# A change to a kernel

A Trainium2 kernel in raw Bass. Each change is traced through the code before it is run; then its result is given, and at the end why.

## The inputs

From the reference program:

~~~python
kernel_name = 'mk_gnn_preln_d1_gnn_r8_e1dc40'
_drawn_inputs = setup_inputs
def setup_inputs(seed: int=0):
    np.random.seed(seed)
    _w = jnp.asarray
    def _rec_inputs():
        import jax
        import jax.numpy as jnp
        _gk = jax.random.key(seed)
        x = -0.000202 + 1 * jax.random.normal(jax.random.fold_in(_gk, 1), (12500, 128), jnp.float32)
        src = jax.random.randint(jax.random.fold_in(_gk, 2), (200000,), 0, 12500, jnp.int32)
        dst = jax.random.randint(jax.random.fold_in(_gk, 3), (200000,), 0, 12500, jnp.int32)
        _o = jnp.argsort(dst, stable=True)
        src = src[_o]
        dst = dst[_o]
        edge_attr_128 = -8.16379e-05 + 0.999858 * jax.random.normal(jax.random.fold_in(_gk, 12), (200000, 128), jnp.float32)
        edge_weight = jax.random.uniform(jax.random.fold_in(_gk, 13), (200000,), jnp.float32, 0.0, 0.999998)
        return (x, src, dst, edge_attr_128, edge_weight)
    x, src, dst, edge_attr_128, edge_weight = _rec_inputs()
    def _L0_gnn_setup():
        import jax, jax.numpy as jnp
        import numpy as np
        N_NODES = 6250
        N_EDGES = 100000
        D = 128
        EPS = 1e-12
        key = jax.random.key(seed)
        ks = jax.random.split(key, 12)
        s = 1.0 / np.sqrt(D)
        return {'node_features': jax.random.normal(ks[0], (N_NODES, D), jnp.float32), 'edge_features': jax.random.normal(ks[1], (N_EDGES, D), jnp.float32), 'src': jax.random.randint(ks[2], (N_EDGES,), 0, N_NODES, jnp.int32), 'dst': jax.random.randint(ks[3], (N_EDGES,), 0, N_NODES, jnp.int32), 'edge_weight_raw': jax.random.uniform(ks[4], (N_EDGES,), jnp.float32), 'W_pool': jax.random.normal(ks[5], (D, D), jnp.float32) * s, 'b_pool': jnp.zeros((D,), jnp.float32), 'W1_self': jax.random.normal(ks[6], (D, D), jnp.float32) * s, 'W1_neigh': jax.random.normal(ks[7], (D, D), jnp.float32) * s, 'b1': jnp.zeros((D,), jnp.float32), 'W2_self': jax.random.normal(ks[8], (D, D), jnp.float32) * s, 'W2_neigh': jax.random.normal(ks[9], (D, D), jnp.float32) * s, 'b2': jnp.zeros((D,), jnp.float32)}
    _L0_gnn_all = _L0_gnn_setup()
    _L0_gnn_in = {k: v for k, v in _L0_gnn_all.items() if k in ('W_pool', 'b_pool', 'W1_self', 'W1_neigh', 'b1', 'W2_self', 'W2_neigh', 'b2')}
    del _L0_gnn_all
    return {'x': x, 'src': src, 'dst': dst, 'edge_attr_128': edge_attr_128, 'edge_weight': edge_weight, 'L0_gnn_W_pool': _L0_gnn_in['W_pool'], 'L0_gnn_b_pool': _L0_gnn_in['b_pool'], 'L0_gnn_W1_self': _L0_gnn_in['W1_self'], 'L0_gnn_W1_neigh': _L0_gnn_in['W1_neigh'], 'L0_gnn_b1': _L0_gnn_in['b1'], 'L0_gnn_W2_self': _L0_gnn_in['W2_self'], 'L0_gnn_W2_neigh': _L0_gnn_in['W2_neigh'], 'L0_gnn_b2': _L0_gnn_in['b2']}
def setup_inputs(seed=0):
    import zlib
    import numpy as np
    out = dict(_drawn_inputs(seed))
    spreads = {'L0_gnn_b_pool': (0.0, 0.8), 'L0_gnn_b1': (0.0, 0.8), 'L0_gnn_b2': (0.0, 0.1)}
    factors = {'edge_weight': 8.0, 'L0_gnn_W_pool': 8.0, 'L0_gnn_W1_neigh': 8.0, 'L0_gnn_W2_neigh': 8.0}
    for name, (base, spread) in spreads.items():
        noise = np.random.default_rng([zlib.crc32(name.encode()), seed]).standard_normal(out[name].shape)
        drawn = base * np.exp(spread * noise) if base else spread * noise
        out[name] = jnp.asarray(drawn.astype(out[name].dtype))
    for name, factor in factors.items():
        out[name] = (out[name] * factor).astype(out[name].dtype)
    return out
~~~

## The kernel

This version passes the check below. Parts that the changes do not touch are left out, as marked.

~~~python
from contextlib import ExitStack
import concourse.bass as bass
from concourse import mybir
P = 128
D = 128
N = 12500
E = 200000
NT = 98
NP = NT * P
TS = 1563
EP = TS * P
T = 16
NB = (TS + T - 1) // T
GT = 4
NGR = (NT + GT - 1) // GT
NG = 16
NX = 16
NS = 3
RW = D + 1
NRS = 3
K = 88
LOADS = [1, 1, 2, 4, 5, 6, 6]
NGX = NGR + K // GT
# ... lines 24 to 33 stand in the diff
NHOT = 4
def quad_steps(u):
    phase, t, n = QUADS[u]
    t = (t + n + 25) // 4 * 4
    while t % 16 == 8 or phase == 0 and any(t + i in XAT for i in range(4)):
        t += 4
    return range(t, t + 4)
def quad_mul(u):
    return QUADS[u][0] * TS + quad_steps(u)[-1] + 1
PICKS = {(phase, t + j * n // NJ): [] for phase, t, n in QUADS for j in range(NJ)}
# ... lines 44 to 85 stand in the diff
    return XAT[t] if t in XAT else K + AT[t]
NEG = -1.0e38
TINY = 1e-12
ALU = mybir.AluOpType
ACT = mybir.ActivationFunctionType
F32 = mybir.dt.float32
BF16 = mybir.dt.bfloat16
I32 = mybir.dt.int32
TWO = 0x40000000
U8 = mybir.dt.uint8
def tiles_of(g):
    if g >= NGR:
        return range(NGR * GT + (g - NGR) * GT, NGR * GT + (g - NGR + 1) * GT)
    return range(g * GT, min(g * GT + GT, NT))
# ... lines 100 to 109 stand in the diff
assert max(OWN) + AHEAD < TS and OWN_FIRST > len(SPLIT) + AHEAD
def own_groups(b):
    return [g for g in range(3 * b, 3 * b + 3) if 0 <= g < NGR]
def own_load_block(g):
# ... lines 114 to 120 stand in the diff
    scan2 = nc.dram_tensor("scan2", (EP, D), F32).ap()
    own1tab = nc.dram_tensor("own1_tab", (NP, D), F32).ap()
    owntab = nc.dram_tensor("own_tab", (NP, D), F32).ap()
    codes = nc.dram_tensor("codes", (QN, 8 * P), BF16).ap()
    with ExitStack() as ctx:
        def sb(name, shape, dt=F32):
            return ctx.enter_context(nc.sbuf_tensor(name, shape, dt))
        def ps(name, shape, dt=F32):
            return ctx.enter_context(nc.psum_tensor(name, shape, dt))
        def sem(name):
            return ctx.enter_context(nc.semaphore(name))
# ... lines 132 to 140 stand in the diff
        TMP = S[:, NS - 1, :, :].rearrange("p t d -> p (t d)")[:, 0:TS]
        SRC = sb("SRC", [P, TS], I32)
        nh, nl = T * NT, T * P
        CP = sb("CP", [P, nh + nl])
        CUR = CP[:, 0:TS].bitcast(I32)
        PRV = CP[:, nh:nh + TS].bitcast(I32)
        HI = CP[:, 0:nh].bitcast(BF16).rearrange("p (k n t) -> p k n t", k=4, t=8)
        LO = CP[:, nh:nh + nl].bitcast(BF16).rearrange("p (k n t) -> p k n t", k=4, t=8)
        EW = sb("EW", [P, TS])
        M = sb("M", [P, TS])
        C = sb("C", [P, TS])
        WS = sb("WS", [P, TS])
        HL = sb("HL", [P, TS + 1])
        HB = HL[:, :].bitcast(BF16)[:, 0:TS]
        LB = HL[:, :].bitcast(BF16)[:, TS + 1:2 * TS + 1]
# ... lines 156 to 162 left out
        at = [0]
        def part(*shape):
# ... lines 165 to 167 left out
            at[0] += n
            assert at[0] <= K * D
            v = U[:, at[0] - n:at[0]]
# ... lines 171 to 175 left out
        LU = (K * D - at[0]) // (GT * P // 2) * GT
        LOU = U[:, at[0]:at[0] + LU * P // 2].bitcast(BF16).rearrange("p (n d) -> p n d", d=D)
# ... lines 178 to 192 left out
        qi = sb("qi", [P, 1], I32)
# ... lines 194 to 196 left out
        q = sb("q", [P, 1], I32)
        ac = sb("ac", [P, 1])
        eqf = sb("eqf", [P, 1])
        dg = S[:, NS - 1, :, :].rearrange("p t d -> p (t d)")[:, TS:TS + 2 * P].rearrange("p (k n) -> p k n", k=2)
# ... lines 201 to 205 left out
        iot = scr[:, :].bitcast(I32)
# ... lines 207 to 217 left out
        eidx = sb("eidx", [P, NT], I32)
# ... lines 219 to 225 left out
        ki = rn[:, :].bitcast(I32)
# ... lines 227 to 229 left out
        pR = [ps(f"pR{i}", [P, 512]) for i in range(2)]
# ... lines 231 to 243 left out
        s_st = sem("s_st")
        s_norm = sem("s_norm")
        s_tp = sem("s_tp")
        s_h0 = sem("s_h0")
        s_pm = sem("s_pm")
        s_feat = sem("s_feat")
        s_fst = [sem(f"s_fst{i}") for i in range(3)]
        s_v = sem("s_v")
        s_dg = sem("s_dg")
        s_bc = sem("s_bc")
# ... lines 254 to 263 stand in the diff
        s_ws = sem("s_ws")
        s_hl = sem("s_hl")
        s_m = sem("s_m")
        s_c = sem("s_c")
        s_sst = [sem(f"s_sst{i}") for i in range(NS)]
        s_oh = sem("s_oh")
        s_hist = sem("s_hist")
        s_hc = sem("s_hc")
        s_cum = sem("s_cum")
        s_e = sem("s_e")
# ... lines 274 to 291 left out
        s_hst = [sem(f"s_hst{i}") for i in range(3)]
        s_qt = sem("s_qt")
        s_qh = sem("s_qh")
        s_qp = sem("s_qp")
        s_qc = sem("s_qc")
        s_x2 = [sem(f"s_xx{i}") for i in range(3)]
        s_y = sem("s_y")
        s_si = [sem(f"s_si{i}") for i in range(2)]
        s_o2 = sem("s_o2")
        s_od = sem("s_od")
        s_ac = sem("s_ac")
        s_pq = sem("s_pq")
        s_qi = sem("s_qi")
# ... lines 305 to 311 stand in the diff
        def rows(tab, g):
            n = len(tiles_of(g))
            return tab[g * GT * P:(g * GT + n) * P, :].rearrange("(j p) d -> p j d", p=P)
        def uses(slot, n, of):
            return len(range(slot, of, n))
        def all_done(eng, sems, of, times=1):
            for i, s in enumerate(sems):
                eng.wait_ge(s, 16 * uses(i, len(sems), of) * times)
        def arrived(eng, sems, i, of=0, times=1):
            n = len(sems)
            eng.wait_ge(sems[i % n], 16 * (times * uses(i % n, n, of) + i // n + 1))
        iota2 = pC[:, :].bitcast(BF16).rearrange("p (n t) -> p n t", t=8)
        def bank(g):
            return g % 2 if g < NGR else 0
        def low_tile(phase, j):
            if phase == 0:
                return LO1[:, j, :]
            return LOU[:, j, :] if j < LU else LOH[:, j - LU, :]
        def third(phase, g, k):
            r = tiles_of(g)
            a, c = r[0], r[-1] + 1
            if k < 2:
                return AB[:, a:c, k, :]
# ... lines 335 to 340 stand in the diff
            second = (pR[0], pC)[QUADS[u][0]]
            return (pM[0][:, :, :].rearrange("p a b -> p (a b)"), second[:, :])[u % 2]
        def sources(phase):
            return (pR[1], pH)[phase][:, :]
        def raw(g):
            if g >= NGR:
                return XR[:, (g - NGR) * GT:(g - NGR + 1) * GT, :]
            return A[:, g * GT:g * GT + len(tiles_of(g)), :]
        def in_quad(bank, n):
            return bank[:, 0:n * P].rearrange("p (k n) -> p k n", k=n)
        def turned(g):
            return F[:, g % 3, :, :] if g >= NGR else raw(g)
        def projected(g):
            return raw(g) if g >= NGR else F[:, g % 3, 0:len(tiles_of(g)), :]
        def raw_arrived(eng, g):
            if g >= NGR:
                for i in range((g - NGR) * GT, (g - NGR + 1) * GT):
# ... lines 358 to 371 stand in the diff
            def load_x(g):
                sp.dma_start(X[:, g % 3, 0:len(tiles_of(g)), :], rows(x, g)).then_inc(s_x2[g % 3], 16)
            sp.dma_start(SRC[:, 0:K], src[:, 0:K]).then_inc(s_srcx, 16)
            g = 0
            for i, n in enumerate(LOADS):
                a, c = g * GT, min((g + n) * GT, NT)
                sp.dma_start(A[:, a:c, :], x[a * P:c * P, :].rearrange("(j p) d -> p j d", p=P)).then_inc(s_x[i], 16)
                g += n
                if i == 1:
                    sp.dma_start(W[:, 0, :], w_pool).then_inc(s_w, 16)
                    sp.dma_start(BB[:, :], b_pool.rearrange("(a d) -> a d", a=1).to_broadcast([P, D])).then_inc(s_bb, 16)
                if i == 3:
                    sp.dma_start(SRC[:, K:TS], src[:, K:TS]).then_inc(s_src, 16)
# ... lines 385 to 391 stand in the diff
            for i, w in enumerate((w1s, w1n, w2s, w2n)):
                sp.dma_start(W[:, i + 1, :], w).then_inc(s_b, 16)
            for g in range(NGR):
                sp.wait_ge(s_feat, g + 1)
# ... lines 396 to 418 stand in the diff
                    if (phase, b) in SOURCES:
                        load_sources(SOURCES[phase, b])
                    if phase == 0:
                        for g in own_groups(b - 3):
                            load_feat(g)
                        for g in own_groups(b - 1):
                            store_own1(g)
                    if phase:
                        for g in range(NGR):
                            if b == own_load_block(g):
# ... lines 429 to 438 stand in the diff
                    sp.dma_start(tab[:, r[0]:r[-1] + 1, :], SR[phase][:, b % NS, 0:len(r), 0:w])\
                        .then_inc(s_sst[b % NS], 16)
            def load_nodes(g):
                if g >= 3:
                    sp.wait_ge(s_qt, g - 2)
                sp.dma_start(RST[:, g % 3, 0:len(tiles_of(g)), :], rows(htab, g)).then_inc(s_ring[g % 3], 16)
            def store_own(g):
                sp.wait_ge(s_qc, g + 1)
                sp.dma_start(rows(owntab, g), F[:, g % 3, 0:len(tiles_of(g)), :]).then_inc(s_os[g % 3], 16)
            def load_own(g):
                sp.dma_start(RST[:, g % 3, 0:len(tiles_of(g)), :], rows(owntab, g)).then_inc(s_ring[g % 3], 16)
            def load_sources(u):
                phase = QUADS[u][0]
                if phase == 0:
                    sp.wait_ge(s_mul, max(t for t, i in XAT.items() if i * D < NT * P // 2 + 8 * P) + 1)
                else:
                    sp.wait_ge(s_hist, NB)
# ... lines 456 to 464 left out
            def load_feat(g):
# ... lines 466 to 468 left out
                sp.dma_start(raw(g), rows(feat, g)).then_inc(s_ring[g % 3], 16)
            def load_own1(g):
                if g >= 3:
                    sp.wait_ge(s_rst, g - 2)
                sp.dma_start(X[:, g % 3, 0:len(tiles_of(g)), :], rows(own1tab, g)).then_inc(s_ring[g % 3], 16)
# ... lines 474 to 477 left out
            for g in range(NGR):
                sp.wait_ge(s_hn, g + 1)
                sp.dma_start(rows(htab, g), A[:, g * GT:g * GT + len(tiles_of(g)), :])\
                    .then_inc(s_hst[g % 3], 16)
# ... lines 482 to 484 left out
            all_done(sp, s_os, NGR, 2)
# ... lines 486 to 489 left out
            for g in range(NGR):
                sp.wait_ge(s_y, g + 1)
                sp.dma_start(rows(out, g), F[:, g % 3, 0:len(tiles_of(g)), :]).then_inc(s_ost[g % 3], 16)
# ... lines 493 to 495 left out
            all_done(sp, s_ost, NGR)
        @block.gpsimd
        def _(pool):
# ... lines 499 to 503 left out
            pool.iota(qi[:, :], pattern=[[0, 1]], base=-1, channel_multiplier=TS).then_inc(s_cst, 1)
# ... lines 505 to 509 left out
            def gather(dst, table, idx, s):
                pool.indirect_dma_start(out=dst, out_offset=None, in_=table,
                                        in_offset=bass.IndirectOffsetOnAxis(ap=idx, axis=0)).then_inc(s, 16)
            def edge_phase(phase):
                table = (feat, htab)[phase]
                for t in [t for ph, t in GORD if ph == phase]:
                    n = slot_of(phase, t)
                    if n >= NG:
                        ph, before = GORD[n - NG]
                        pool.wait_ge(s_mul, ph * TS + before + 1)
                    c = column(t)
                    gather(G[:, n % NG, :], table, SRC[:, c:c + 1], s_g[n % NG])
            def fix_runs(phase):
                tab = (scan1, scan2)[phase]
                w = (RW, D)[phase]
                all_done(pool, s_sst, NB, phase + 1)
                if phase == 0:
                    pool.wait_ge(s_q, 1)
                gather(FR[:, 0:w], tab, q[:, 0:1], s_fg)
                pool.wait_ge(s_ff, phase + 1)
                pool.indirect_dma_start(out=tab, out_offset=bass.IndirectOffsetOnAxis(ap=q[:, 0:1], axis=0),
                                        in_=FR[:, 0:w], in_offset=None).then_inc(s_fs, 16)
                pool.wait_ge(s_fs, 16 * (phase + 1))
            def node_rows(phase):
                tab = (scan1, scan2)[phase]
# ... lines 535 to 537 left out
                for j in range(NT):
# ... lines 539 to 543 left out
                    gather(NR[:, g % NRS, j % GT, 0:w], tab, eidx[:, j:j + 1], s_n[j % (NRS * GT)])
            pool.wait_ge(s_srcx, 16)
            for t, i in XAT.items():
# ... lines 547 to 550 left out
            all_done(pool, s_fst, NGR)
# ... lines 552 to 554 left out
            all_done(pool, s_hst, NGR)
# ... lines 556 to 559 left out
        def _(act):
            def deviation(g):
                r = tiles_of(g)
# ... lines 563 to 565 left out
            def normalise(g):
                act.wait_ge(s_st, g + 1)
                for j in tiles_of(g):
# ... lines 569 to 573 left out
                act.activation(projected(g), projected(g), ACT.Relu).then_inc(s_feat, 1)
            act.wait_ge(s_v, 1)
            for i in range(NGR + 3):
                if i < NGR:
                    deviation(i)
                if 0 <= i - 1 < NGR:
                    normalise(i - 1)
                if 0 <= i - 3 < NGR:
                    rectify(i - 3)
# ... lines 583 to 616 stand in the diff
                else:
                    arrived(act, s_g, n)
                    v = G[:, n % NG, :]
                if t % 4 == 0 and (phase or t >= 8):
                    act.wait_ge(s_cmb, phase * TS + max(t - 4, 0))
                act.activation(scaled(t), v, ACT.Copy, scale=EW[:, t:t + 1]).then_inc(s_mul, 1)
                if (phase, t) in TAKEN:
                    u = TAKEN[phase, t]
# ... lines 625 to 638 stand in the diff
                    arrived(act, s_sst, b - NS)
                act.activation(S[:, b % NS, 0:len(r), D], WS[:, r[0]:r[-1] + 1], ACT.Copy).then_inc(s_wc, 1)
                if b == 1:
                    act.activation(HB[:, :], PRV, ACT.Copy)
                    act.activation(LB[:, :], CUR, ACT.Copy).then_inc(s_hl, 1)
                if 0 <= b - 1 < NGX - NGR:
                    deviation(NGR + b - 1)
                if 0 <= b - 2 < NGX - NGR:
                    normalise(NGR + b - 2)
                if 0 <= b - 5 < NGX - NGR:
                    rectify(NGR + b - 5)
            for g in range(NGR):
                r = tiles_of(g)
# ... lines 652 to 656 left out
                act.wait_ge(s_ssq, g + 1)
                act.activation(nr[:, r[0]:r[-1] + 1], ss[:, r[0]:r[-1] + 1], ACT.Sqrt).then_inc(s_nsq, 1)
                act.wait_ge(s_rn, g + 1)
                for j in r:
                    ins = act.activation(A[:, j, :], RST[:, g % 3, j % GT, :], ACT.Relu,
                                         scale=rn[:, j:j + 1])
                ins.then_inc(s_hn, 1)
            act.wait_ge(s_nt, NGR)
            all_done(act, s_hst, NGR)
# ... lines 666 to 671 stand in the diff
                            n = len(tiles_of(g))
                            act.wait_ge(s_qt, g + 1)
                            act.activation(NTT[:, g % 2, 0:n, :], in_quad(pR[0], n), ACT.Copy).then_inc(s_qh, 1)
        @block.vector
        def _(dve):
            chain = [0]
            def link(ins):
                chain[0] += 1
                ins.then_inc(s_v, 1)
# ... lines 681 to 683 left out
            def stats(g):
                raw_arrived(dve, g)
                for j in tiles_of(g):
                    ins = dve.bn_stats(st6[:, g % 2, j % GT, :], raw(g)[:, j % GT, :])
                link(ins)
                for j in tiles_of(g):
                    ins = dve.bn_aggr(mv[:, j, :], st6[:, g % 2, j % GT, :])
                ins.then_inc(s_var, 1)
            def scales(g):
                r = tiles_of(g)
# ... lines 694 to 698 left out
            def turn(g):
                dve.wait_ge(s_tp, g + 1)
                if g == NGR:
                    all_done(dve, s_fst, NGR)
                if g >= NGR + 3:
                    dve.wait_ge(s_pm, g - 2)
                dve.tensor_copy(turned(g), pT[bank(g)][:, 0:len(tiles_of(g)), :]).then_inc(s_h0, 1)
            def add_bias(g):
# ... lines 707 to 709 left out
                n = len(tiles_of(g))
# ... lines 711 to 713 left out
            for i in range(NGR + 3):
                if i < NGR:
                    stats(i)
                if 0 <= i - 1 < NGR:
                    scales(i - 1)
                if 0 <= i - 2 < NGR:
                    turn(i - 2)
                if 0 <= i - 3 < NGR:
                    add_bias(i - 3)
# ... lines 723 to 730 stand in the diff
                    link(dve.tensor_scalar(ints[:, 0:4 * P], ints[:, 4 * P:8 * P], P, None, ALU.add))
                    link(dve.tensor_scalar(ints, ints, 16, TWO, ALU.logical_shift_left, ALU.bitwise_or))
                    dve.tensor_copy(QB[0:QN, :], QX[0:QN, :]).then_inc(s_qe, 1)
            dve.wait_ge(s_ew, 16)
            dve.wait_ge(s_cst, 8)
            dve.wait_ge(s_c, 1)
            dve.wait_ge(s_qs, 16)
            def prelude():
                dve.tensor_copy(TMP[:, :], CUR[:, :])
                link(dve.tensor_copy(qb[:, :], qi[:, :]))
                dve.tensor_tensor(eqf[:, :], TMP[:, 0:1], TMP[:, TS - 1:TS], ALU.is_equal)
# ... lines 742 to 750 left out
                dve.tensor_scalar(kcode[:, :].bitcast(I32), ki[:, :].rearrange("p (j k) -> p j k", k=2)[:, :, 1],
                                  16, TWO, ALU.logical_shift_left, ALU.bitwise_or)
                dve.tensor_scalar(dg[:, 0, :], ident[:, :], ac[:, 0:1], None, ALU.mult)
                dve.tensor_scalar(dg[:, 1, :], ident[:, :], TMP[:, TS - 1:TS], None, ALU.mult).then_inc(s_dg, 1)
# ... lines 755 to 766 left out
            def combine(phase, t):
                b, i = t // T, t % T
                g = scaled(t)
                o = SR[phase][:, b % NS, i, 0:D]
                if i == 0 and b >= NS:
                    arrived(dve, s_sst, b - NS, phase * NB)
                elif i == 0 and phase:
                    dve.wait_ge(s_sst[b], 16 * uses(b, NS, NB))
                if t % 4 == 0:
                    dve.wait_ge(s_mul, phase * TS + min(t + 4, TS))
# ... lines 777 to 779 left out
                dve.wait_ge(s_cmb, phase * TS + t)
                prev = SR[phase][:, (t - 1) // T % NS, (t - 1) % T, 0:D]
# ... lines 782 to 802 left out
            def run_ends():
                dve.wait_ge(s_hist, NB)
# ... lines 805 to 827 left out
                dve.tensor_tensor(FR[:, 0:D], FR[:, 0:D], scr[:, :],
                                  (ALU.add, ALU.max)[phase == 0]).then_inc(s_ff, 1)
            def pick(u, j):
                phase, k = QUADS[u][0], u * NJ + j
                if j == 0:
                    arrived(dve, s_si, u)
                    dve.wait_ge(s_o2, k)
                    link(dve.tensor_copy(sources(phase), SE[phase][:, u % 2, :]))
                if k >= NHOT:
# ... lines 837 to 848 stand in the diff
                dve.tensor_tensor(raw(g), in_quad(pR[g % 2], n), BO[0][:, :].unsqueeze(1).to_broadcast([P, n, D]),
                                  ALU.add).then_inc(s_rc, 1)
            def keep_own(g):
                dve.wait_ge(s_qp, g + 1)
                if g >= 3:
                    arrived(dve, s_os, g - 3, NGR)
                n = len(tiles_of(g))
                dve.tensor_tensor(F[:, g % 3, 0:n, :], in_quad(pR[1], n),
                                  BO[1][:, :].unsqueeze(1).to_broadcast([P, n, D]), ALU.add).then_inc(s_qc, 1)
            def beside(b, i):
                if i == T - 1 and b == 0:
                    prelude()
                if i == 0 and b == H0:
                    dve.wait_ge(s_hl, 1)
                for k in hist_of(b):
                    if i == (3, 11)[k % 2]:
                        one_hots(k)
                if (b, i) == (HE + 1, 12):
                    run_ends()
                if (b, i) == (HE + 2, 6):
                    run_indices()
# ... lines 870 to 877 stand in the diff
                    stats(NGR + b - 1)
                if i == 7 and 0 <= b - 3 < NGX - NGR:
                    turn(NGR + b - 3)
                if i == 14 and 0 <= b - 4 < NGX - NGR:
                    add_bias(NGR + b - 4)
            for b in range(NB):
                for t in steps_of(b):
                    combine(0, t)
                    for u, j in PICKS.get((0, t), ()):
                        pick(u, j)
                    beside(b, t % T)
            carry(0)
            dve.wait_ge(s_od, K1)
            def node_scales(g):
                r = tiles_of(g)
# ... lines 893 to 899 left out
            def copy_rows(phase, g):
                n = len(tiles_of(g))
# ... lines 902 to 905 left out
            def add_scaled(phase, g, to):
                dve.wait_ge(s_mm, phase * NGR + g + 1)
                arrived(dve, s_ring, g, NGR, (1, 3)[phase])
                for j in tiles_of(g):
                    ins = dve.scalar_tensor_tensor(out=to[:, j % GT, :], in0=pM[g % 2][:, j % GT, :],
# ... lines 911 to 913 left out
            for i in range(NGR + 1):
# ... lines 915 to 919 left out
                if i < NGR:
                    node_scales(i)
                    copy_rows(0, i)
                if i >= 1:
                    r = tiles_of(i - 1)
                    c = slice(r[0], r[-1] + 1)
                    dve.wait_ge(s_nsq, i)
                    link(dve.tensor_scalar(nr[:, c], nr[:, c], TINY, None, ALU.max))
                    dve.reciprocal(rn[:, c], nr[:, c]).then_inc(s_rn, 1)
# ... lines 929 to 936 stand in the diff
                    pick(u, j)
            carry(1)
            for i in range(NGR + 1):
                if i >= 1:
                    g = i - 1
                    n = len(tiles_of(g))
                    link(add_scaled(1, g, pM[g % 2]))
                    arrived(dve, s_x2, g)
                    if g >= 3:
# ... lines 946 to 952 left out
        def _(pe):
            def project(o, lhs, w):
                return pe.matmul(o, lhs, W[:, w, :], start=True, stop=True)
            def turn(g):
# ... lines 957 to 959 left out
                for j in tiles_of(g):
                    ins = pe.transpose(pT[bank(g)][:, j % GT, :], raw(g)[:, j % GT, :], ident[:, :])
                ins.then_inc(s_tp, 1)
            def pool_features(g):
# ... lines 964 to 966 left out
                for j in tiles_of(g):
# ... lines 968 to 977 left out
            def histogram(k):
                pe.wait_ge(s_oh, k + 1)
                r = steps_of(k)
                for i, t in enumerate(r):
                    v = 2 * (k % 2) + i // 8
                    ins = pe.matmul(pH[:, 0:NT], LO[:, v, :, i % 8], HI[:, v, :, i % 8],
                                    start=(t == 0), stop=(t == TS - 1))
                ins.then_inc(s_hist, 1)
            def read_picked(u):
                pe.wait_ge(s_ac, u + 1)
                if u >= 1:
                    pe.wait_ge(s_mul, quad_mul(u - 1))
                for i in range(4):
                    ins = pe.transpose(pT[0][:, i, :], ROWS[QUADS[u][0]][:, i * P:(i + 1) * P], ident[:, :])
                ins.then_inc(s_pq, 1)
            def picks(phase, t):
                for u, j in PICKS.get((phase, t), ()):
# ... lines 995 to 1001 stand in the diff
                    for i in range(2):
                        hot = HOT[phase][:, k % NHOT, 4 * P * i:4 * P * (i + 1)]
                        v = 2 * j + i
                        pe.matmul(picked(u), AB[:, v, 0, :], hot, start=(v == 0), stop=False)
                        pe.matmul(picked(u), AB[:, v, 1, :], hot, start=False, stop=False)
                        ins = pe.matmul(picked(u), low_tile(phase, v), hot, start=False, stop=(v == NT - 1))
                    ins.then_inc(s_od, 1)
                if (phase, t) in READ:
                    read_picked(READ[phase, t])
            def project_own1(g):
                if g >= 2:
                    pe.wait_ge(s_rc, g - 1)
                n = len(tiles_of(g))
                for i, j in enumerate(tiles_of(g)):
                    ins = project(in_quad(pR[g % 2], n)[:, i, :], A[:, j, :], 1)
                ins.then_inc(s_rp, 1)
# ... lines 1018 to 1026 stand in the diff
                    if phase == 0:
# ... lines 1028 to 1034 stand in the diff
                    pe.wait_ge(s_dg, 1)
                    pe.matmul(pC[:, 0:P], ones[:, :], dg[:, 0, :], start=True, stop=True)
                    pe.matmul(pC[:, P:2 * P], ones[:, :], dg[:, 1, :], start=True, stop=True).then_inc(s_bc, 1)
                if 0 <= b - 3 < NGX - NGR:
                    turn(NGR + b - 3)
                if 0 <= b - 4 < NGX - NGR:
                    pool_features(NGR + b - 4)
                for g in own_groups(b):
# ... lines 1043 to 1050 stand in the diff
                    if t == T * (HE + 2):
                        pe.wait_ge(s_hc, 1)
                        pe.matmul(pC[:, 256:256 + NT], upper[:, :], deg[:, :], start=True, stop=True)
                        pe.matmul(pC[:, 0:NT], ones[:, :], deg[:, :], start=True,
                                  stop=True).then_inc(s_cum, 1)
            def carry(phase):
                pe.wait_ge(s_cmb, (phase + 1) * TS)
                last = TS - 1
                pe.transpose(pC[:, 0:P], SR[phase][:, last // T % NS, last % T, 0:D], ident[:, :]).then_inc(s_lt, 1)
                pe.wait_ge(s_cx, phase + 1)
                pe.transpose(pC[:, P:2 * P], CX[:, 0:P], ident[:, :]).then_inc(s_cp, 1)
            def node_stage(phase, read):
                for g in range(NGR):
                    k = phase * NGR + g
                    for j in tiles_of(g):
# ... lines 1066 to 1071 left out
                    for j in tiles_of(g):
# ... lines 1073 to 1077 left out
            def turn_own(g):
# ... lines 1079 to 1081 left out
                n = len(tiles_of(g))
                for i in range(n):
                    ins = pe.transpose(in_quad(pR[0], n)[:, i, :], RST[:, g % 3, i, :], ident[:, :])
                ins.then_inc(s_qt, 1)
            def project_own(g):
                pe.wait_ge(s_qh, g + 1)
                if g >= 1:
                    pe.wait_ge(s_qc, g)
                n = len(tiles_of(g))
                for i in range(n):
                    ins = project(in_quad(pR[1], n)[:, i, :], NTT[:, g % 2, i, :], 3)
# ... lines 1093 to 1099 stand in the diff
                    g = OWN[t + AHEAD]
                    if g < NGR:
                        turn_own(g)
                    if g >= 1:
# ... lines 1104 to 1110 stand in the diff
    import concourse.bacc as bacc
    from concourse.bass_utils import run_bass_kernel_spmd
    def filled(a, before, n, value):
        a = np.asarray(a)
        o = np.full((n,) + a.shape[1:], value, a.dtype)
        o[before:before + a.shape[0]] = a
        return o
    dstx = filled(dst, 1, EP + 1, N)
    dstx[0] = -1
# ... lines 1120 to 1127 stand in the diff
    arrays, args = {}, []
    for name, a in zip(_NAMES, given):
        a = np.ascontiguousarray(np.asarray(a))
        arrays[f"in_{name}"] = a
        args.append(nc.dram_tensor(f"in_{name}", a.shape, mybir.dt.from_np(a.dtype), kind="ExternalInput").ap())
    out = nc.dram_tensor("out_0", (NP, D), F32, kind="ExternalOutput").ap()
    build(nc, *args, out)
    r = run_bass_kernel_spmd(nc, [arrays], core_ids=[0])
    return r.results[0]["out_0"][:N]
~~~

## The check

Each version is built for the chip and then run in the instruction-level simulator with its race detector on. The run must end, and the outputs must be finite and agree with the reference within bounds. A version can fail by a data race, a semaphore race, a deadlock, NaN or inf, wrong values, a read of memory that it has not written, or a refusal by the build. The simulator fills memory that was never written with NaN and refuses most reads of bytes that still belong to an earlier tile.

## Change 1, to the kernel above

~~~diff
--- before.py
+++ after.py
@@ -24,10 +24,10 @@
 XAT = {128 + 6 * i: i for i in range(K)}
 SEQ = [t for t in range(TS) if t not in XAT]
 NJ = NT // 2
-SPL = 76
+SPL = 40
 SPL1 = 160
-Q1 = [(0, 568 + 68 * i, 68) for i in range(14)]
-Q2 = [(1, SPL + 62 * i, 62) for i in range(22)]
+Q1 = [(0, 568 + 64 * i, 64) for i in range(15)]
+Q2 = [(1, SPL + 59 * i, 59) for i in range(25)]
 QUADS = Q1 + Q2
 QN = len(QUADS)
 K1 = len(Q1) * NJ
@@ -44,42 +44,21 @@
 for u, (phase, t, n) in enumerate(QUADS):
     for j in range(NJ):
         PICKS[phase, t + j * n // NJ].append((u, j))
-SOURCES = {(phase, t // T - 3): u for u, (phase, t, n) in enumerate(QUADS)}
+SOURCES = {(phase, max(t // T - 3, 0)): u for u, (phase, t, n) in enumerate(QUADS)}
 TAKEN = {(phase, t + n + 7): u for u, (phase, t, n) in enumerate(QUADS)}
 READ = {(phase, t + n + 11): u for u, (phase, t, n) in enumerate(QUADS)}
 SPLIT = [(g, k) for r in range(0, NGR, 2) for k in range(3) for g in range(r, min(r + 2, NGR))]
-SPLIT_AT = {gk: n for n, gk in enumerate(SPLIT)}
-assert len(SPLIT) < SPL
-SPLIT_STEPS = {SPL1 + 4 * n: n for n in range(len(SPLIT))}
+SPLIT_STEPS = [{n: SPL1 + 4 * n for n in range(len(SPLIT))}, {n: n // 2 for n in range(len(SPLIT))}]
+SPLIT_PLACES = [{t: [n for n in places if places[n] == t] for t in places.values()} for places in SPLIT_STEPS]
+assert max(SPLIT_PLACES[1]) < SPL
+SCALAR_LAG = 6
 PAT = {(QUADS[u][0], t): (u, i) for u in range(QN) for i, t in enumerate(quad_steps(u))}
-RL = 16
-CH = P // RL
-NGS = 2
-STEPS = (SEQ, range(TS))
-PER = 6.9
-RATE = 1.4
-def chunk_block(phase, c):
-    return STEPS[phase][int(PER * c)] // T
-def row_block(phase, m):
-    return (STEPS[phase][int(P * (m + 1) / RATE)] + 8 + T - 1) // T
-ROWT = [(phase, T * (chunk_block(phase, CH * k + CH - 1) + 2) + 9) for phase in range(2) for k in range(26)]
-ROWA = [(phase, T * row_block(phase, m) + 11) for phase in range(2) for m in range((15, 16)[phase])]
-RAT = {pt: k for k, pt in enumerate(ROWT)}
-AAT = {pt: m for m, pt in enumerate(ROWA)}
-NRT = [len([1 for ph, t in ROWT if ph == phase]) for phase in range(2)]
-NRA = [len([1 for ph, t in ROWA if ph == phase]) for phase in range(2)]
-ROWORD = ROWT
-ROWORDA = ROWA
-ORDER = [{t: n for n, t in enumerate(steps)} for steps in STEPS]
-BYROW = {**RAT, **AAT}
-assert all(t < TS and t not in XAT and (phase, t) not in PAT for phase, t in BYROW)
-assert len(BYROW) == len(RAT) + len(AAT) <= P
-GORD = [(0, t) for t in SEQ if (0, t) not in PAT and (0, t) not in BYROW] + \
-    [(1, t) for t in range(TS) if (1, t) not in PAT and (1, t) not in BYROW]
+GORD = [(0, t) for t in SEQ if (0, t) not in PAT] + [(1, t) for t in range(TS) if (1, t) not in PAT]
 SLOT = {pt: n for n, pt in enumerate(GORD)}
 AT = {t: n for n, t in enumerate(SEQ)}
 H0 = 3
 HE = 92
+HS = 34
 def slot_of(phase, t):
     return SLOT.get((phase, t))
 def column(t):
@@ -100,10 +79,10 @@
 def steps_of(b):
     return range(b * T, min(b * T + T, TS))
 def hist_of(b):
-    early = 2 * (30 - H0)
-    if b < 30:
+    early = 2 * (HS - H0)
+    if b < HS:
         return [k for k in (2 * (b - H0), 2 * (b - H0) + 1) if k >= 0]
-    return [k for k in range(early, NB) if 30 + (k - early) * (HE - 30) // (NB - early) == b]
+    return [k for k in range(early, NB) if HS + (k - early) * (HE - HS) // (NB - early) == b]
 AHEAD = 16
 OWN_FIRST, OWN_EACH = 120, 57
 OWN = {OWN_FIRST + OWN_EACH * g: g for g in range(NGR + 1)}
@@ -114,7 +93,7 @@
     return (OWN_FIRST + OWN_EACH * g - AHEAD) // T - 2
 def own_store_block(g):
     return (OWN_FIRST + OWN_EACH * (g + 1)) // T + 1
-def build(nc, x, src, srcq, srcr, dstx, ew, w_pool, b_pool, w1s, w1n, b1, w2s, w2n, b2, out):
+def build(nc, x, src, srcq, dstx, ew, w_pool, b_pool, w1s, w1n, b1, w2s, w2n, b2, out):
     feat = nc.dram_tensor("feat_tab", (NP, D), F32).ap()
     htab = nc.dram_tensor("h_tab", (NP, D), F32).ap()
     scan1 = nc.dram_tensor("scan1", (EP, RW), F32).ap()
@@ -132,9 +111,6 @@
         A = sb("A", [P, NT, D])
         AB = A[:, :, :].rearrange("p n d -> p (n d)").bitcast(BF16).rearrange("p (n k d) -> p n k d", k=2, d=D)
         G = sb("G", [P, NG, D])
-        GR = sb("GR", [P, NGS, D])
-        GA = sb("GA", [P, NGS, D])
-        IX = sb("IX", [P, P], I32)
         S = sb("S", [P, NS, T, RW])
         S2 = S[:, :, :, :].rearrange("p n t d -> p n (t d)")[:, :, 0:T * D].rearrange("p n (t d) -> p n t d", d=D)
         SR = (S, S2)
@@ -254,10 +230,6 @@
         s_q = sem("s_q")
         s_g = [sem(f"s_g{i}") for i in range(NG)]
         s_xg = [sem(f"s_xg{i}") for i in range(NX)]
-        s_row = [sem(f"s_row{i}") for i in range(NGS)]
-        s_arow = [sem(f"s_arow{i}") for i in range(NGS)]
-        s_ixl = sem("s_ixl")
-        s_ix = sem("s_ix")
         s_mul = sem("s_mul")
         s_cmb = sem("s_cmb")
         s_wc = sem("s_wc")
@@ -305,7 +277,7 @@
         s_qe = sem("s_qe")
         s_qs = sem("s_qs")
         s_sp = sem("s_sp")
-        s_sd = sem("s_sd")
+        s_sd = [sem(f"s_sd{i}") for i in range(2)]
         s_ring = [sem(f"s_ring{i}") for i in range(3)]
         s_os = [sem(f"s_os{i}") for i in range(3)]
         s_ost = [sem(f"s_ost{i}") for i in range(3)]
@@ -335,6 +307,9 @@
             if phase == 0:
                 return LO1[:, a:c, :]
             return LOU[:, a:c, :] if c <= LU else LOH[:, a - LU:c - LU, :]
+        def split_done(eng, phase, g, k):
+            before = phase * 3 * len(range(g % 2, NGR, 2))
+            eng.wait_ge(s_sd[g % 2], before + 3 * (g // 2) + k + 1)
         def scaled(t):
             return (pT, pM)[t // 4 % 2][1][:, t % 4, :]
         def picked(u):
@@ -358,14 +333,6 @@
                     arrived(eng, s_xg, i)
             else:
                 eng.wait_ge(s_x[max(i for i in range(len(LOADS)) if sum(LOADS[:i]) <= g)], 16)
-        flat = [tab.rearrange("n d -> (n d)").bitcast(U8) for tab in (feat, htab)]
-        def row_offsets(eng, k, p, name):
-            regs = [eng.alloc_register(f"{name}{k}_{p + r}") for r in range(RL)]
-            eng.load(regs, IX[k:k + 1, p:p + RL])
-            return regs
-        def fetch_row(eng, to, phase, reg, s):
-            at = eng.snap(reg, donate=True)
-            eng.dma_start(to.bitcast(U8), flat[phase][bass.ds(at, 4 * D)].rearrange("(a d) -> a d", a=1)).then_inc(s, 16)
         block = ctx.enter_context(nc.Block())
         @block.sync
         def _(sp):
@@ -385,7 +352,6 @@
                     sp.dma_start(CUR[:, :], dstx[1:EP + 1].rearrange("(p t) -> p t", p=P)).then_inc(s_dst, 16)
                     sp.dma_start(PRV[:, :], dstx[0:EP].rearrange("(p t) -> p t", p=P)).then_inc(s_dst, 16)
                     sp.dma_start(EW[:, :], ew.rearrange("(p t) -> p t", p=P)).then_inc(s_ew, 16)
-                    sp.dma_start(IX[:, :], srcr).then_inc(s_ixl, 16)
                     sp.dma_start(QX[0:QN, 4 * P:8 * P].bitcast(I32), srcq).then_inc(s_qi, 16)
             for i, b in enumerate((b1, b2)):
                 sp.dma_start(BO[i][:, :], b.rearrange("(a d) -> a d", a=1).to_broadcast([P, D])).then_inc(s_b, 16)
@@ -396,23 +362,9 @@
                 sp.dma_start(rows(feat, g), F[:, g % 3, 0:len(tiles_of(g)), :]).then_inc(s_fst[g % 3], 16)
             sp.wait_ge(s_qe, 1)
             sp.dma_start(codes, QB[0:QN, :]).then_inc(s_qs, 16)
-            ahead = []
-            def load_chunk(phase, c):
-                ahead[:] = row_offsets(sp, phase * NRT[0] + c // CH, c % CH * RL, "row")
-            def fetch_chunk(phase, c):
-                k, i = phase * NRT[0] + c // CH, c % CH
-                if i == 0 and k >= NGS:
-                    ph, before = ROWORD[k - NGS]
-                    sp.wait_ge(s_mul, ph * TS + before + 1)
-                for r in range(RL):
-                    p = i * RL + r
-                    fetch_row(sp, GR[p:p + 1, k % NGS, :], phase, ahead[r], s_row[k % NGS])
             def store_blocks(phase):
                 w = RW if phase == 0 else D
                 tab = (scan1 if phase == 0 else scan2).rearrange("(p t) d -> p t d", p=P)
-                if phase == 0:
-                    sp.wait_ge(s_ix, 1)
-                load_chunk(phase, 0)
                 all_done(sp, (s_fst, s_hst)[phase], NGR)
                 for b in range(NB):
                     r = steps_of(b)
@@ -429,10 +381,6 @@
                                 load_nodes(g)
                             if b == own_store_block(g):
                                 store_own(g)
-                    for c in [c for c in range(CH * NRT[phase]) if chunk_block(phase, c) == b]:
-                        fetch_chunk(phase, c)
-                        if c + 1 < CH * NRT[phase]:
-                            load_chunk(phase, c + 1)
                     sp.wait_ge(s_cmb, phase * TS + r[-1] + 1)
                     if phase == 0:
                         sp.wait_ge(s_wc, b + 1)
@@ -583,34 +531,12 @@
                 if i == 13:
                     act.wait_ge(s_m, 1)
                     act.activation(C[:, :], M[:, :], ACT.Identity, scale=-NEG, bias=neg[:, 0:1]).then_inc(s_c, 1)
-            ahead = []
-            def fetch_rows(phase, t):
-                if t not in ORDER[phase]:
-                    return
-                n = ORDER[phase][t]
-                for q in [q for q in range(int(RATE * n), int(RATE * (n + 1))) if q < P * NRA[phase]]:
-                    k, p = phase * NRA[0] + q // P, q % P
-                    if p == 0 and k >= NGS:
-                        ph, before = ROWORDA[k - NGS]
-                        act.wait_ge(s_mul, ph * TS + before + 1)
-                    if p % RL == 0:
-                        ahead[:] = row_offsets(act, len(RAT) + k, p, "arow")
-                    fetch_row(act, GA[p:p + 1, k % NGS, :], phase, ahead[p % RL], s_arow[k % NGS])
             def multiply(phase, t):
-                fetch_rows(phase, t)
                 n = slot_of(phase, t)
                 if (phase, t) in PAT:
                     u, i = PAT[phase, t]
                     act.wait_ge(s_pq, u + 1)
                     v = pT[0][:, i, :]
-                elif (phase, t) in RAT:
-                    k = RAT[phase, t]
-                    act.wait_ge(s_row[k % NGS], 16 * P * (k // NGS + 1))
-                    v = GR[:, k % NGS, :]
-                elif (phase, t) in AAT:
-                    k = AAT[phase, t]
-                    act.wait_ge(s_arow[k % NGS], 16 * P * (k // NGS + 1))
-                    v = GA[:, k % NGS, :]
                 elif n is None:
                     act.wait_ge(s_feat, NGR + XAT[t] // GT + 1)
                     v = XR[:, XAT[t], :]
@@ -625,14 +551,23 @@
                     act.wait_ge(s_od, (u + 1) * NJ)
                     act.wait_ge(s_pq, u)
                     act.activation(ROWS[phase], picked(u), ACT.Copy).then_inc(s_ac, 1)
+            def split(phase, t):
+                for n in SPLIT_PLACES[phase].get(t - SCALAR_LAG, ()):
+                    g, k = SPLIT[n]
+                    if g % 2 == 0:
+                        act.wait_ge(s_sp, phase * len(SPLIT) + n + 1)
+                        if phase == 0:
+                            act.wait_ge(s_mul, t + 1)
+                        act.activation(third(phase, g, k), in_quad(pR[0], len(tiles_of(g))),
+                                       ACT.Copy).then_inc(s_sd[0], 1)
             act.wait_ge(s_ew, 16)
             act.wait_ge(s_h0, NGR)
-            act.wait_ge(s_ix, 1)
             all_done(act, s_fst, NGR)
             for b in range(NB):
                 r = steps_of(b)
                 for t in r:
                     multiply(0, t)
+                    split(0, t)
                 if b == 0:
                     act.wait_ge(s_ws, 1)
                 if b >= NS:
@@ -666,6 +601,7 @@
             for b in range(NB):
                 for t in steps_of(b):
                     multiply(1, t)
+                    split(1, t)
                     if t in OWN:
                         g = OWN[t]
                         if g < NGR:
@@ -723,8 +659,6 @@
                 if i == 12:
                     dve.wait_ge(s_dst, 32)
                     dve.tensor_tensor(M[:, :], CUR[:, :], PRV[:, :], ALU.is_equal).then_inc(s_m, 1)
-                    dve.wait_ge(s_ixl, 16)
-                    dve.tensor_scalar(IX[:, :], IX[:, :], 9, None, ALU.logical_shift_left).then_inc(s_ix, 1)
                 if i == 14:
                     dve.wait_ge(s_qi, 16)
                     ints = QX[0:QN, :].bitcast(I32)
@@ -837,12 +771,14 @@
                     dve.wait_ge(s_od, max(phase * K1, k - NHOT + 1))
                 dve.tensor_scalar(HOT[phase][:, k % NHOT, :], sources(phase).bitcast(BF16), kcode[:, j:j + 1], None,
                                   ALU.is_equal).then_inc(s_o2, 1)
-            def split(phase, n):
-                g, k = SPLIT[n]
-                if n == 0 and phase:
-                    all_done(dve, s_hst, NGR)
-                dve.wait_ge(s_sp, phase * len(SPLIT) + n + 1)
-                dve.tensor_copy(third(phase, g, k), in_quad(pR[g % 2], len(tiles_of(g)))).then_inc(s_sd, 1)
+            def split(phase, t):
+                for n in SPLIT_PLACES[phase].get(t, ()):
+                    g, k = SPLIT[n]
+                    if g % 2:
+                        if (phase, g, k) == (1, 1, 0):
+                            all_done(dve, s_hst, NGR)
+                        dve.wait_ge(s_sp, phase * len(SPLIT) + n + 1)
+                        dve.tensor_copy(third(phase, g, k), in_quad(pR[1], len(tiles_of(g)))).then_inc(s_sd[1], 1)
             def add_own1(g):
                 dve.wait_ge(s_rp, g + 1)
                 n = len(tiles_of(g))
@@ -870,8 +806,7 @@
                 for n, g in enumerate(own_groups(b)):
                     if i == 4 * n + 2:
                         add_own1(g)
-                if T * b + i in SPLIT_STEPS:
-                    split(0, SPLIT_STEPS[T * b + i])
+                split(0, T * b + i)
                 if i == 1 and 0 <= b - 2 < NGX - NGR:
                     scales(NGR + b - 2)
                 if i == 5 and 0 <= b - 1 < NGX - NGR:
@@ -929,8 +864,7 @@
             dve.wait_ge(s_b, 96)
             for t in range(TS):
                 combine(1, t)
-                if t < len(SPLIT):
-                    split(1, t)
+                split(1, t)
                 if OWN.get(t, 0) >= 1:
                     keep_own(OWN[t] - 1)
                 for u, j in PICKS.get((1, t), ()):
@@ -995,7 +929,8 @@
                     k = u * NJ + j
                     if k == 0:
                         pe.wait_ge(s_add, NGX)
-                        pe.wait_ge(s_sd, len(SPLIT))
+                        split_done(pe, 0, NGR - 1, 2)
+                        split_done(pe, 0, NGR - 2, 2)
                     if j == 0 and u >= 2:
                         pe.wait_ge(s_ac, u - 1)
                     pe.wait_ge(s_o2, k + 1)
@@ -1018,9 +953,8 @@
             def split(phase, n):
                 g, k = SPLIT[n]
                 o = in_quad(pR[g % 2], len(tiles_of(g)))
-                done = phase * len(SPLIT)
                 if k:
-                    pe.wait_ge(s_sd, done + SPLIT_AT[g, k - 1] + 1)
+                    split_done(pe, phase, g, k - 1)
                     pe.matmul(o, nident[:, :], third(phase, g, k - 1), start=False, stop=True,
                               skip_group_check=True).then_inc(s_sp, 1)
                 else:
@@ -1028,7 +962,7 @@
                         pe.wait_ge(s_rc, NGR)
                         arrived(pe, s_ring, g)
                     if g >= 2:
-                        pe.wait_ge(s_sd, done + SPLIT_AT[g - 2, 2] + 1)
+                        split_done(pe, phase, g - 2, 2)
                     pe.matmul(o, ident[:, :], raw(g), start=True, stop=True).then_inc(s_sp, 1)
             for b in range(NB):
                 if b == 1:
@@ -1043,8 +977,8 @@
                     project_own1(g)
                 for t in steps_of(b):
                     picks(0, t)
-                    if t in SPLIT_STEPS:
-                        split(0, SPLIT_STEPS[t])
+                    for n in SPLIT_PLACES[0].get(t, ()):
+                        split(0, n)
                     for k in hist_of(b):
                         if t % T == (7, 15)[k % 2]:
                             histogram(k)
@@ -1093,7 +1027,8 @@
                 ins.then_inc(s_qp, 1)
             for n in range(len(SPLIT)):
                 split(1, n)
-            pe.wait_ge(s_sd, 2 * len(SPLIT))
+            split_done(pe, 1, NGR - 1, 2)
+            split_done(pe, 1, NGR - 2, 2)
             for t in range(TS):
                 picks(1, t)
                 if t + AHEAD in OWN:
@@ -1104,7 +1039,7 @@
                         project_own(g - 1)
             carry(1)
             node_stage(1, s_y)
-_NAMES = ["x", "src", "srcq", "srcr", "dstx", "ew", "w_pool", "b_pool", "w1s", "w1n", "b1", "w2s", "w2n", "b2"]
+_NAMES = ["x", "src", "srcq", "dstx", "ew", "w_pool", "b_pool", "w1s", "w1n", "b1", "w2s", "w2n", "b2"]
 def kernel(x, src, dst, edge_attr_128, edge_weight, L0_gnn_W_pool, L0_gnn_b_pool, L0_gnn_W1_self,
            L0_gnn_W1_neigh, L0_gnn_b1, L0_gnn_W2_self, L0_gnn_W2_neigh, L0_gnn_b2):
     import numpy as np
@@ -1120,8 +1055,7 @@
     order = sorted(range(TS), key=column)
     srcs = filled(src, 0, EP, 0).reshape(P, TS)
     srcq = np.stack([srcs[:, list(quad_steps(u))].T.reshape(-1) for u in range(QN)])
-    srcr = filled(np.stack([srcs[:, t] for _, t in BYROW]), 0, P, 0)
-    given = [filled(x, 0, NP, 0), srcs[:, order], srcq, srcr, dstx, filled(edge_weight, 0, EP, 0),
+    given = [filled(x, 0, NP, 0), srcs[:, order], srcq, dstx, filled(edge_weight, 0, EP, 0),
              L0_gnn_W_pool, L0_gnn_b_pool, L0_gnn_W1_self, L0_gnn_W1_neigh, L0_gnn_b1,
              L0_gnn_W2_self, L0_gnn_W2_neigh, L0_gnn_b2]
     nc = bacc.Bacc("TRN2", target_bir_lowering=False, num_devices=1)
~~~

### Trace

1. The hunks in order.
- Constants: SPL 76→40; Q1 becomes 15 quads of 64 steps, Q2 25 of 59; so QN=40, K1=735.
- SOURCES is clamped at block 0. SPLIT_STEPS and SPLIT_PLACES hold a schedule per phase, with SCALAR_LAG=6. The row-fetch tables go, and GORD takes back their steps. HS=34 moves the histogram.
- GR, GA, IX, their semaphores, `srcr` and the SP/ACT row DMAs go.
- `s_sd` becomes two semaphores, with `split_done` counting on them.
- ACT gains `split` for even groups (pR[0]); DVE keeps odd groups (pR[1]). PE waits through `split_done` and loops over SPLIT_PLACES.

2. Removed names. Are waits left behind? `s_ix`, `s_ixl`, `s_row`, `s_arow` lose waits and increments together: DVE's shift, ACT's and SP's `s_ix` waits, and `multiply`'s two branches. `srcr` leaves the `build` signature, `_NAMES` and `given`, so positions agree. The former row steps enter GORD, so `slot_of` finds a slot, and `edge_phase` gathers them with `pool.wait_ge(s_mul, ph * TS + before + 1)` as for any other.

3. Split numbering. NGR=25. SPLIT runs (0,0),(1,0),(0,1),(1,1),(0,2),(1,2),(2,0)… to n=71, then (24,0),(24,1),(24,2) as n=72..74. Even groups number 13 and odd 12. Even increments come as g=0 k=0,1,2, g=2 k=0,1,2, so the count after (g,k) is 3*(g//2)+k+1, which is what `split_done` asks. The phase 1 base is 39 for even, 36 for odd. Phase 0's final waits are 36+2+1=39 and 33+2+1=36: all increments. Each semaphore has one incrementing engine in order, so no other increment can meet a wait.

4. PSUM banks of the split. Can ACT read pR[0] while PE writes it? ACT waits `s_sp` ≥ n+1. PE's next write to pR[0] is the same group's next k, behind `split_done(pe, phase, g, k - 1)`, or group g+2's k=0, behind `split_done(pe, phase, g - 2, 2)`. The write between goes to pR[1]. An `s_sp` value of n+1 is attached to the matmul, whose completions the Trainium skill's TensorE page puts in program order. Ordered.

5. What ACT overwrites. `third(0,g,k)` for k<2 lies over A tile g, which PE read in its k=0 matmul; `s_sp` covers that read, and PE had waited for `s_rc` and `s_ring`. For k=2 it is LO1, whose definition is left out. The bound `i * D < NT * P // 2 + 8 * P` in `load_sources` suggests it sits over XR's first 49 tiles. Then group g covers XR tiles 2g and 2g+1, last read at t=128+6(2g+1)=134+12g; an even group's k=2 has place 160+4(3g+4)=176+12g, and ACT copies 6 later. Its `act.wait_ge(s_mul, t + 1)` makes its own multiplies complete first. For phase 1, A is still being stored to htab; ACT has `all_done(act, s_hst, NGR)` before the loop. DVE's matching wait moved to (1,1,0), which is its first phase 1 split, n=1. Closed on both engines.

6. Phase 1 deadlock, the tight place. PE issues all 75 splits before any pick. DVE at place τ waits for odd n=2τ+1. PE reaches it only after even n-1, which needs even n-3, placed τ-1 and copied by ACT after multiply τ+5. Can ACT get there while DVE stands after combine τ?
- τ=1: ACT needs step 6; its wait at t=4 is `s_cmb` ≥ TS. Met.
- τ=3: n=7 follows n=6 (g=2), which needs n=4, copied at ACT step 8. Step 8 waits for `s_cmb` ≥ TS+4. DVE has finished combines 0..3, so the count is TS+4. Met exactly.
- τ=7: ACT step 12 asks TS+8, and combines 0..7 give it.
- τ=35: step 40 asks TS+36, and combines 0..35 give it.
In general the request is at most TS+τ+1, the available count. DVE's own `s_mul` wait inside combine asks at most t+4 multiplies, and ACT reaches those without the split in question. A lag of 6 has no slack, but suffices.

7. End of phase 1 splits. Places 36 and 37 hold 72,73 and 74, all even. ACT takes 72 and 73 at step 42: it copies 72, PE then issues 73, ACT copies it. At step 43 it takes 74. Step 40's wait is TS+36; no wait falls at 41 to 43. PE meanwhile cannot pick. Does DVE block? Picks start at t=40, and HOT has four slots; picks at 40,41,42,43 fill the slots and the one at 44 waits for PE. By then ACT has all it needs for step 43. Released.

8. Phase 0 deadlock. Places are four steps apart. DVE at place t waits for odd n; the even copy needed by n-1 was made by ACT at t-6. The tail: n=72,73,74 at 448,452,456; PE at 452 waits for ACT step 454, which asks only early combines. Histogram double-buffering looks back two chunks, as far as the `k % 2` indexing shows, so DVE is not held meanwhile.

9. Quads. Phase 0 starts at 568+64u; steps are 656+64u, above the last XAT step 650; the last is 1552..1555. TAKEN is 1535, READ 1539. Phase 1's last starts at 1456, TAKEN 1522, READ 1526, steps 1540..1543. All are below 1563, with READ before the steps. For u=15: picks end at 97, taken 106, read 110, used 124..127. `read_picked` waits for the previous quad's multiplies, far behind. `ROWS[0]` is first written at 639 rather than 643; the XR tiles still unread are 86 and 87 in both cases.

10. Parity shift. Q1 now has odd length, so u=14 ends phase 0 in pM[0], and u=15 opens phase 1 in pC. Is pM[0] free for `node_stage(0)`? PE passed `s_ac` ≥ 15 in `read_picked`. Is pC free at t=40? PE waits for `s_o2`, given by DVE after its carry and combine 40. `s_si` alternates by u%2 with u//2+1, unbroken across the phases. `s_od` thresholds use K1=735.

11. Sources. u=15 loads in block 0 of phase 1 instead of block 1. SP has passed `all_done` on `s_hst`, which follows nearly all node work, and `load_sources` waits for `s_hist` NB. Its remaining waits are left out. Later blocks are 3, 6, 10…: no key repeats.

12. Histogram. Chunks 0..61 take blocks 3..33; 62..97 take 34+(k-62)*58//36, from 34 to 90, at most one a block. All 98 are issued once, in order, before `run_ends` at block 93.

13. Operands. ACT's copy reads PSUM fp32 [P,n,128] and writes bf16 to SBUF, legal. Memory shrinks. `codes` and QX rows grow to 40, within a [P] tile if QX has P partitions; that line is left out.

14. Weighing. No fault is found. The riskiest new access is ACT's copy from pR[0] over A and the low parts, closed by `act.wait_ge(s_sp, phase * len(SPLIT) + n + 1)` and the `split_done` waits; the lag closes by the count of step 6. Left-out aliases of LOH and SE[1] remain the doubt. The forecast is a pass.

Verdict before the run: it passes the check (chance of passing: 84 in 100).

### Result

The version passed the check. It also gave the right result on a Trainium2 chip.

## Why change 1 passed

A near version deadlocked:

~~~text
DeadlockException: Deadlock detected!
simulate(): machine quiescent with 44 timeline(s) still parked — deadlock:
  core 0 I-18505: parked on SemWait { wait: SyncWait { sync_type: semaphore, id: 164, ant_name: Some("s_cmb"), wait_mode: sem_ge_imm, wait_value: Some(1607), wait_reg: None }, receive_overhead_ns: 8 }
  core 0 I-29579: parked on SemWait { wait: SyncWait { sync_type: semaphore, id: 219, ant_name: Some("s_si1"), wait_mode: sem_ge_imm, wait_value: Some(128), wait_reg: None }, receive_overhead_ns: 11 }
[cut]
~~~

From that version to this one:

~~~diff
--- before.py
+++ after.py
@@ -45,5 +45,5 @@
     for j in range(NJ):
         PICKS[phase, t + j * n // NJ].append((u, j))
-SOURCES = {(phase, t // T - 3): u for u, (phase, t, n) in enumerate(QUADS)}
+SOURCES = {(phase, max(t // T - 3, 0)): u for u, (phase, t, n) in enumerate(QUADS)}
 TAKEN = {(phase, t + n + 7): u for u, (phase, t, n) in enumerate(QUADS)}
 READ = {(phase, t + n + 11): u for u, (phase, t, n) in enumerate(QUADS)}
~~~

The place most easily broken is the first phase 1 quad. With 15 quads in Q1 it is u=15, starting at step `SPL` = 40. SP issues a quad's load only where `if (phase, b) in SOURCES:` holds for a block b from 0. Without the clamp the key is 40//16 - 3 = -1, which no block has, so the load is never issued. The older start, 76, gave 4 - 3 = 1. `max(t // T - 3, 0)` makes the key (1, 0), and SP issues the load before block 0's store wait.

The message matches. The pick's `arrived(dve, s_si, u)` for u=15 asks `s_si1` for 16*(15//2+1) = 128, the parked value; that timeline is likely DVE's. It stands after combine 40 with `s_cmb` at 1563+41 = 1604. The other parked wait, 1607 = TS+44, is likely ACT's at step 48, from `phase * TS + max(t - 4, 0)`. The one differing line explains both.

The rule comes from the code: every quad that is picked must have its load key within the blocks that SP walks. The new ACT split also holds: at τ=3 ACT asks TS+4, which combines 0..3 supply. The simulator pass agrees with these counts; the right chip result is separate evidence.

The trace in hindsight. Step 11 decided it by placing the load in block 0, but it never worked out the unclamped key, -1. Its "u=15 loads in block 0 of phase 1 instead of block 1" is false as to the quad: before, u=14 loaded in block 1.

Step 5's "an even group's k=2 has place 160+4(3g+4)=176+12g" fails for g=24: n is 74, the place 456, not 464. It is still after the XR reads.

Step 7's "no wait falls at 41 to 43" is false beyond `s_cmb`: `arrived(act, s_g, n)` and the split's `s_sp` waits remain.

Step 4's "The write between goes to pR[1]" fails for group 24, whose three matmuls to pR[0] have no odd group's between them, and the next writer of pR[0] after (24,2) is a pick or `turn_own`. The `split_done` waits still order each of these.

Steps 5, 8, 11 and 13 leaned on left-out lines (LO1, one-hot waits, `load_sources`, QX). The pass shows no fault from them in this run.

To carry over. When a change moves the first start of a schedule keyed by block minus a lead, compute the first key by hand and check that the loop reaches it, then match it to the consumer's semaphore count.
